# A change to a kernel

A Trainium2 kernel in raw Bass. Each change is traced through the code before it is run; then its result is given, and at the end why.

## The inputs

From the reference program:

~~~python
kernel_name = 'mk_cond_resid_d4_seqx_r2_4a7519'
~~~

The reference program's inputs, by name, type and shape:

~~~text
x: float32 [16, 512, 512]
cond_1024: float32 [16, 512]
itok_BxS_2_50255: int32 [16, 512]
L0_cond_conv_b: float32 [512]
L0_cond_Wp: float32 [512, 128]
L0_cond_bp: float32 [128]
L0_cond_Ws: float32 [512, 64]
L0_cond_bs: float32 [64]
L0_cond_A_log: float32 [64]
L0_cond_dt_log: float32 [64]
L0_cond_Wo: float32 [64, 512]
L0_cond_bo: float32 [512]
L1_cond_Wx: float32 [512, 2048]
L1_cond_Wh: float32 [512, 2048]
L1_cond_b: float32 [2048]
L2_cond_time_maa_k: float32 [512]
L2_cond_time_maa_r: float32 [512]
L2_cond_w_recept: float32 [512, 512]
L2_cond_w_key: float32 [16, 512, 1024]
L2_cond_w_value: float32 [16, 1024, 512]
~~~

## The kernel

This version passes the check below. Parts that the changes do not touch are left out, as marked.

~~~python
from contextlib import ExitStack
import concourse.bass as bass
from concourse import mybir
F32 = mybir.dt.float32
I32 = mybir.dt.int32
F32R = mybir.dt.float32r
ALU = mybir.AluOpType
ACT = mybir.ActivationFunctionType
AX = mybir.AxisListType
P = 128
B, T, D = 16, 512, 512
KD = D // P
H = 512
N_STATE = 64
TAPS = 16
# ... lines 16 to 18 left out
LSTEPS = 16
LTILE = LSTEPS * B
NLT = T // LSTEPS
HALO = (TAPS - 1) * B
WIN = HALO + LTILE
# ... lines 24 to 28 left out
HCOLS = 2 * P
NBLK = 4 * H // P
# ... lines 31 to 33 left out
class Carver:
    SLAB = 212800
    def __init__(self, nc, ctx):
        self.nc, self.top, self.last, self.made = nc, 0, 0, 0
        self.base = -(-nc.sbuf_base // 32) * 32
        ctx.enter_context(nc.sbuf_tensor("slab", [P, self.SLAB // 4], F32))
    def __call__(self, *shape, dt=F32, at=None):
# ... lines 41 to 43 left out
        self.last = self.top if at is None else at
        if at is None:
# ... lines 46 to 48 left out
        return self.nc.alloc_sbuf_tensor_at(f"buf{self.made}", [P, *shape], dt, offset=self.base + self.last)[:]
def build(nc, ins, out):
    x2_d = nc.dram_tensor("x2_scratch", (P, KD, B, T), F32, kind="Internal").ap()
    slot_d = nc.dram_tensor("slot_scratch", (NTOK,), I32, kind="Internal").ap()
    rows_d = nc.dram_tensor("expert_in_scratch", (E * CAP, D), F32, kind="Internal").ap()
    y_d = nc.dram_tensor("expert_out_scratch", (E * CAP + 1, D), F32, kind="Internal").ap()
    with ExitStack() as ctx:
        carve = Carver(nc, ctx)
        banks = [ctx.enter_context(nc.psum_tensor(f"bank{i}", [P, 512], F32)) for i in range(8)]
        ident = carve(P)
        cond = carve(KD, B)
        slot, place = carve(NTILE).bitcast(I32), carve(NTILE).bitcast(I32)
        keep = dict(ident=ident, cond=cond, slot=slot, place=place)
        base = carve.top
        recur_phase(nc, ctx, ins, carve, banks, keep, x2_d, slot_d, rows_d, y_d)
        carve.top = base
        expert_phase(nc, ctx, ins, carve, banks, keep, rows_d, y_d)
        carve.top = base
        finish_phase(nc, ctx, ins, carve, banks, keep, x2_d, y_d, out)
def recur_phase(nc, ctx, ins, carve, banks, keep, x2_d, slot_d, rows_d, y_d):
    ident, cond, slot, place = keep["ident"], keep["cond"], keep["slot"], keep["place"]
# ... lines 70 to 75 stand in the diff
    xw = [carve(LSTEPS, NBLK, B) for _ in range(2)]
    xw_at = carve.last - 4 * LSTEPS * NBLK * B
    window = carve(KD, WIN)
    center = carve(KD, LTILE)
    conv = carve(KD, LTILE)
    x1_hi, x1_lo = ([carve(KD, LTILE, dt=F32R) for _ in range(2)] for _ in range(2))
    stream = [carve(KD, B, 1 + LSTEPS) for _ in range(4)]
    zeros = carve(ZROWS * D, at=carve.last - 4 * KD * (B + LTILE))
    hist = carve(KD, LSTEPS * B)
    mix, rows = carve(KD, P), carve(D)
    wp, ws = carve(KD, 2 * N_STATE), carve(KD, N_STATE)
    wo_pair, wo_rest = carve(D, dt=F32R), carve(D, dt=F32R)
    bias, conv_b, maa_k, maa_last, maa_now = carve(NBLK), carve(KD), carve(KD), carve(KD), carve(KD)
    bp_b, bp_c, bs, a_log, dt_log = [carve(1)[0:N_STATE] for _ in range(5)]
    delta, decay = carve(1)[0:N_STATE], carve(1)[0:N_STATE]
    scratch = carve(8)[0:N_STATE]
    index = carve(1).bitcast(I32)
    decays = carve(B, LSTEPS)[0:N_STATE]
    c_gate, z_relu, z_abs = [carve(LTILE)[0:N_STATE] for _ in range(3)]
    drive, state = carve(B, LSTEPS)[0:N_STATE], carve(B, LSTEPS)[0:N_STATE]
    y = carve(LTILE)[0:N_STATE]
    y_pair, y_high = carve(LTILE, dt=F32R), carve(LTILE, dt=F32R)
    turned_g = [carve(8, 32) for _ in range(2)]
    wo = carve(D, at=carve.last - 4 * 8 * 32)
    pre = [carve(8, B) for _ in range(2)]
    gate = [carve(6, B) for _ in range(2)]
    gcand, cell, term_f, term_i, tanh_c = ([carve(2, B) for _ in range(2)] for _ in range(5))
    slot_i = carve(SEG).bitcast(I32)
    bo_rows, ones = mix.rearrange("p k n -> p (k n)"), rows[:, 0:LTILE]
    BO_HIGH, BO_LOW, OUT_ROWS = 64, 96, 97
    at = xw_at
    ids, hashed = carve(SEG, at=at).bitcast(I32), carve(SEG, at=at + 256).bitcast(I32)
# ... lines 108 to 114 stand in the diff
        (conv_b, ins["conv_b"]), (wp, ins["Wp"]), (ws, ins["Ws"]), (wo[0:N_STATE], ins["Wo"]),
        (wo[N_STATE:], ins["Wo"]), (bo_rows[BO_HIGH:BO_HIGH + 1], ins["bo"]), (bo_rows[BO_LOW:BO_LOW + 1], ins["bo"]), (bp_b, ins["bp"][0]), (bp_c, ins["bp"][1]), (bs, ins["bs"]),
        (a_log, ins["A_log"]), (dt_log, ins["dt_log"]), (maa_k, ins["maa_k"]), (bias, ins["b"])]
    small_loads = 16 * len(small)
    names = ["ids_landed", "cond_landed", "consts", "steps", "offsets_made", "slots_stored", "slots_landed",
             "small_landed", "wx_landed", "wh_landed", "zeros_made", "zero_stored", "wx_hi_ready", "wx_ready",
             "window_zeroed", "bufs_zeroed", "gate_zeroed", "rest_zeroed", "wo_high", "wo_ready", "y_ones", "y_made", "y_high_ready", "small_ready", "conv_done", "proj_part",
# ... lines 122 to 130 stand in the diff
    x_dram = ins["xT"]
    LOT, ENDS = 8, 4
    CONVS = KD * TAPS
    CONV_AT = [[0, 5, 10, 15, 18, 21, 24, 28, 32], [0, 5, 10, 13, 17, 20, 23, 27, 32]]
    PROJECT_AT, INPUTS_AT, PROJECT_NEXT_AT, OUTPUTS_AT = 1, (7, 14), 9, (10, 11)
    SOFT_AT, SCAN_AT, BLOCK_AT, SPLIT_AT, KEEP_X2_AT = 2, 4, (11, 12), (12, 13), (7, 15)
    SCALE_AT, MIX_AT, TURN_AT, ROWS_AT = (4, 9), (5, 10), (6, 13), (7, 14)
    LOW_AT = (13, 14)
    def tiles(eng, body):
        for n in range(ENDS):
            body(n, n // 2, n % 4, 4)
        with eng.Fori(1, (NLT - 2 * ENDS) // LOT + 1) as lot:
            for i in range(LOT):
                body(LOT * lot - (LOT - ENDS) + i, LOT // 2 * lot - (LOT - ENDS) // 2 + i // 2, i % 4, 4)
        for n in range(NLT - ENDS, NLT):
# ... lines 146 to 151 stand in the diff
        return slice(st * B, (st + 1) * B)
    with nc.Block() as block:
        @block.sync
        def _(sp):
            def load_center(m):
                if later(m, 1):
                    sp.wait_ge(s["x1_ready"], 2 * m)
# ... lines 159 to 179 stand in the diff
            src = slot_d.rearrange("(b c t) -> b t c", b=B, t=STEPS)
            for b in range(B):
                sp.dma_start(slot[b * STEPS:(b + 1) * STEPS, :], src[b], allow_slow_non_contiguous=True)\
                    .then_inc(s["slots_landed"], 16)
            sp.dma_start(place, slot_d.rearrange("(c p) -> p c", p=P), allow_slow_non_contiguous=True)\
                .then_inc(s["slots_landed"], 16)
            def tile(n, pair, four, ahead):
                if later(n, 1):
                    sp.wait_ge(s["x2_done"], 2 * n)
                    sp.sem_inc(s["sp_passed"], 1)
                    sp.dma_start(x2_d.rearrange("p c b t -> p (c b) t")[:, :, bass.ds((n - 1) * LSTEPS, LSTEPS)],
                                 stream[four - 1].rearrange("p c b t -> p (c b) t")[:, :, 1:])\
                        .then_inc(s["x2_stored"][(four + 1) % 2], 16)
                if ahead >= 4:
                    load_window(n + 4, 0)
                if ahead >= 3:
                    load_center(n + 3)
                if ahead >= 4:
                    load_window(n + 4, 1)
            tiles(sp, tile)
            sp.wait_ge(s["x2_done"], 2 * NLT)
            sp.dma_start(x2_d.rearrange("p c b t -> p (c b) t")[:, :, (NLT - 1) * LSTEPS:],
                         stream[3].rearrange("p c b t -> p (c b) t")[:, :, 1:])\
                .then_inc(s["x2_stored"][1], 16)
            for par in range(2):
                sp.wait_ge(s["x2_stored"][par], 16 * NLT // 2)
        @block.gpsimd
        def _(pool):
            g = nc.gpsimd
            g.memset(window[:, :, 0:HALO], 0.0).then_inc(s["window_zeroed"], 1)
            g.memset(ident, 0.0).then_inc(s["consts"], 1)
            g.memset(before, 0.0).then_inc(s["consts"], 1)
            g.memset(segment, 1.0).then_inc(s["consts"], 1)
            g.iota(expert_no, pattern=[[1, E], [0, SEG]], base=0, channel_multiplier=0,
                   allow_small_or_imprecise_dtypes=True).then_inc(s["consts"], 1)
            g.iota(slot_base, pattern=[[CAP, E], [0, SEG]], base=-1 - E * CAP, channel_multiplier=0,
                   allow_small_or_imprecise_dtypes=True).then_inc(s["consts"], 1)
            pool.wait_ge(s["consts"], 5)
            g.affine_select(out=ident, in_=ident, compare_op=ALU.not_equal, fill=1.0, base=0,
                            pattern=[[-1, P]], channel_multiplier=1).then_inc(s["consts"], 1)
            g.affine_select(out=before, in_=before, compare_op=ALU.is_ge, fill=1.0, base=0,
                            pattern=[[-1, P]], channel_multiplier=1).then_inc(s["consts"], 1)
            g.memset(segment[:, :, 0:1], 0.0).then_inc(s["consts"], 1)
# ... lines 223 to 228 left out
            pool.wait_ge(s["cond_landed"], 16)
            for hf in range(2):
                g.tensor_scalar(hist[:, two(hf), at_step(LSTEPS - 1)], cond[:, two(hf), :], 2.0, None, ALU.mult)\
                    .then_inc(s["h_ready"][hf], 1)
            g.memset(zeros, 0.0).then_inc(s["zeros_made"], 1)
            def scatter(m, u):
                r = 2 * m + u
                if later(m, 1) or u:
                    pool.wait_ge(s["scattered"], 16 * r)
                    pool.sem_inc(s["pool_passed"], 1)
                g.tensor_copy(index, slot[:, r:r + 1] if isinstance(r, int) else slot[:, bass.ds(r, 1)])\
                    .then_inc(s["index_ready"], 1)
                pool.wait_ge(s["index_ready"], r + 1)
                pool.wait_ge(s["rows_ready"], r + 1)
                pool.sem_inc(s["pool_passed"], 1)
                g.indirect_dma_start(out=rows_d, out_offset=bass.IndirectOffsetOnAxis(ap=index, axis=0),
                                     in_=rows, in_offset=None, bounds_check=E * CAP - 1,
                                     oob_is_err=False).then_inc(s["scattered"], 16)
            pool.wait_ge(s["zeros_made"], 1)
            pool.wait_ge(s["wh_landed"], 16)
# ... lines 249 to 252 left out
            g.tensor_scalar(stream[0][:, :, :, 0], cond, 2.0, None, ALU.mult).then_inc(s["halo_ready"], 1)
            def tile(n, pair, four, ahead):
                if later(n, 1):
                    pool.wait_ge(s["x2_done"], 2 * n)
                    pool.sem_inc(s["pool_passed"], 1)
                    g.tensor_copy(stream[four][:, :, :, 0], stream[four - 1][:, :, :, LSTEPS])\
                        .then_inc(s["halo_ready"], 1)
                    if isinstance(n, int) and n == 1:
                        pool.wait_ge(s["zero_stored"], 16 * (E * CAP // (ZROWS * P) + 1))
                        pool.wait_ge(s["slots_landed"], 16 * (B + 1))
                    for u in range(2):
                        scatter(n - 1, u)
            tiles(pool, tile)
            for u in range(2):
                scatter(NLT - 1, u)
            pool.wait_ge(s["scattered"], 16 * 2 * NLT)
        @block.tensor
# ... lines 270 to 288 stand in the diff
                if later(m, 1):
                    pe.wait_ge(s["x1_ready"], 2 * m - 1 + q)
                if q == 1 and later(m, 3):
                    pe.wait_ge(s["rows_ready"], 2 * (m - 3) + 1)
                for k in (2 * q, 2 * q + 1):
                    part = out_ps[q][:, (k - 2 * q) * LTILE:(k - 2 * q + 1) * LTILE]
                    mm(part, wo_pair[:, k * P:(k + 1) * P], y_pair, start=True, stop=False)
                    last = mm(part, wo_rest[0:OUT_ROWS, k * P:(k + 1) * P], y_high[0:OUT_ROWS], start=False, stop=True)
                last.then_inc(s["out_done"], 1)
            def turn_rows(m, u):
                r = 2 * m + u
                if later(m, 1) or u:
                    pe.wait_ge(s["rows_ready"], r)
                pe.wait_ge(s["mixed"], KD * (r + 1))
                for k in range(KD):
                    last = nc.tensor.transpose(rows_ps[:, k * P:(k + 1) * P], mix[:, k, :], ident)
                last.then_inc(s["rows_turned"], 1)
            def input_products(m, par, q):
                if q == 0:
                    pe.wait_ge(s["x1_split"], 2 * (m + 1))
                if later(m, 1) or q >= 2:
                    pe.wait_ge(s["xw_ready"], NBLK * m + q - 1)
                cols = slice(q * P, (q + 1) * P)
                for k in range(KD):
                    last = split_products(nc, xw_ps[q % 2][:, 0:LTILE], (wx_hi[:, k, cols], wx_lo[:, k, cols]),
                                          (x1_hi[par][:, k, :], x1_lo[par][:, k, :]), k == 0, k == KD - 1)
                last.then_inc(s["xw_summed"], 1)
            def recur(hf, ks, slot_at):
                for k in ks:
                    for j in range(KD):
                        last = mm(gate_ps[hf][32 * j:32 * j + B, 0:HCOLS], hist[:, k, at_step(slot_at)],
                                  wh[:, k, j * GCOLS + hf * HCOLS:j * GCOLS + (hf + 1) * HCOLS], start=k == 0,
                                  stop=k == KD - 1, skip_group_check=True)
                return last
            pe.wait_ge(s["consts"], 8)
            pe.wait_ge(s["steps"], 6)
            nc.tensor.matmul(psum_off[:, 0:E], before, count[:, :, SEG - 1], start=True,
                             stop=True).then_inc(s["offsets_made"], 1)
# ... lines 327 to 347 stand in the diff
            pe.wait_ge(s["wh_landed"], 16)
            pe.wait_ge(s["gate_zeroed"], 2)
            pe.wait_ge(s["h_ready"][0], 1)
            for hf in range(2):
                recur(hf, (0, 1), LSTEPS - 1)
            def tile(n, pair, four, ahead):
                for st in range(LSTEPS):
                    t = LSTEPS * n + st
                    pe.wait_ge(s["h_ready"][1], t + 1)
                    for hf in range(2):
                        recur(hf, (2, 3), (st - 1) % LSTEPS).then_inc(s["g_done"][hf], 1)
                    if ahead >= 1:
                        input_products(n + 1, (four + 1) % 2, st)
                    if ahead >= 2 and st == PROJECT_AT:
                        project(n + 2, 1)
                    if later(n, 1) and st in TURN_AT:
# ... lines 364 to 367 left out
                    if ahead >= 3 and st in INPUTS_AT:
                        inputs(n + 3, INPUTS_AT.index(st))
                    if ahead >= 2 and st in OUTPUTS_AT:
                        outputs(n + 2, OUTPUTS_AT.index(st))
                    if ahead >= 3 and st == PROJECT_NEXT_AT:
                        project(n + 3, 0)
                    if not (ahead == 0 and st == LSTEPS - 1):
                        pe.wait_ge(s["h_ready"][0], t + 2)
                        pe.wait_ge(s["turned"][1], t + 1)
# ... lines 377 to 382 left out
        def _(act):
            a = nc.scalar.activation
            def soft_first(m):
                act.wait_ge(s["proj_part"], 2 * m + 2)
                if later(m, 1):
                    act.wait_ge(s["y_made"], m)
                a(c_gate, proj_ps[N_STATE:2 * N_STATE, :], ACT.Tanh, bias=bp_c).then_inc(s["gate_c_ready"], 1)
                a(z_relu, proj_ps[0:N_STATE, :], ACT.Relu, bias=bp_b)
                a(z_abs, proj_ps[0:N_STATE, :], ACT.Abs, bias=bp_b).then_inc(s["soft_abs"], 1)
                act.wait_ge(s["soft_abs"], m + 1)
                a(z_abs, z_abs, ACT.Exp, scale=-1.0).then_inc(s["soft_exp"], 1)
            def soft_last(m):
                act.wait_ge(s["soft_exp"], m + 3)
                a(z_abs, z_abs, ACT.Ln, bias=1.0).then_inc(s["soft_ready"], 1)
            def state_high(m):
# ... lines 398 to 400 left out
                a(y_pair[0:N_STATE], y, ACT.Copy).then_inc(s["y_high_ready"], 1)
                a(y_high[0:N_STATE], y, ACT.Copy).then_inc(s["y_high_ready"], 1)
            def split_high(m, four, q):
                act.wait_ge(s["x1_ready"], 2 * m + q + 1)
                if later(m, 2):
                    act.wait_ge(s["xw_summed"], NBLK * (m - 1))
                a(x1_hi[four % 2][:, two(q), :].rearrange("p k (b t) -> p (k b) t", b=B),
                  stream[four][:, two(q), :, 1:].rearrange("p k b t -> p (k b) t"), ACT.Copy)\
                    .then_inc(s["x1_hi_ready"], 1)
            def keep_inputs(m, par, q):
                act.wait_ge(s["xw_summed"], NBLK * m + q + 1)
                a(xw[par][:, :, q, :], xw_ps[q % 2][:, 0:LTILE].rearrange("p (b t) -> p t b", b=B), ACT.Identity,
                  bias=bias[:, q:q + 1], scale=0.5).then_inc(s["xw_ready"], 1)
            def weigh_last(m, four, u):
                r = 2 * m + u
                if later(m, 1) or u:
                    act.wait_ge(s["rows_turned"], r)
                if not later(m, 1):
                    act.wait_ge(s["share_ready"], 2)
                act.wait_ge(s["halo_ready"], m + 1)
                act.wait_ge(s["x2_done"], r + 1)
                for k in range(KD):
                    a(mix[:, k, :].rearrange("p (b t) -> p b t", b=B), stream[four][:, k, :, 8 * u:8 * u + 8],
                      ACT.Copy, scale=maa_last[:, k:k + 1])\
                        .then_inc(s["weighed"], 1)
            def keep_rows(m, u):
                r = 2 * m + u
                act.wait_ge(s["rows_turned"], r + 1)
                if later(m, 1) or u:
                    act.wait_ge(s["scattered"], 16 * r)
                a(rows, rows_ps[:, :], ACT.Copy).then_inc(s["rows_ready"], 1)
            act.dma_start(ids, ins["ids"]).then_inc(s["ids_landed"], 16)
            act.wait_ge(s["rest_zeroed"], 1)
# ... lines 434 to 440 stand in the diff
            a(wo_pair, wo, ACT.Copy, scale=2.0).then_inc(s["wo_high"], 1)
            a(wo_rest[N_STATE:], bo_rows[N_STATE:], ACT.Copy, scale=2.0).then_inc(s["wo_high"], 1)
            for i, src in enumerate((dt_log, a_log)):
                a(scratch[:, i:i + 1], src, ACT.Abs).then_inc(s["small_ready"], 1)
            act.wait_ge(s["small_ready"], 2)
            for i in range(2):
                a(scratch[:, i:i + 1], scratch[:, i:i + 1], ACT.Exp, scale=-1.0).then_inc(s["soft_exp"], 1)
# ... lines 448 to 466 stand in the diff
                for st in range(LSTEPS):
                    t1 = LSTEPS * n + st + 1
                    for hf in range(2):
                        act.wait_ge(s["pre_ready"][hf], t1)
                        a(gate[hf], pre[hf][:, 0:6, :], ACT.Tanh, scale=0.5).then_inc(s["ifo_ready"][hf], 1)
                        a(gcand[hf], pre[hf][:, 6:8, :], ACT.Tanh).then_inc(s["g_ready"][hf], 1)
                        act.wait_ge(s["c_ready"][hf], t1)
                        a(tanh_c[hf], cell[hf], ACT.Tanh, scale=0.5).then_inc(s["tc_ready"][hf], 1)
                    if ahead >= 1:
                        keep_inputs(n + 1, (four + 1) % 2, st)
                    if ahead >= 2 and st == SOFT_AT:
                        soft_first(n + 2)
                    if ahead >= 2 and st == SOFT_AT + 1:
                        soft_last(n + 2)
                    if ahead >= 2 and st == SCAN_AT + 4:
                        state_high(n + 2)
                    if ahead >= 2 and st in SPLIT_AT:
                        split_high(n + 2, (four + 2) % 4, SPLIT_AT.index(st))
                    if later(n, 1) and st in SCALE_AT:
                        weigh_last(n - 1, (four - 1) % 4, SCALE_AT.index(st))
                    if later(n, 1) and st in ROWS_AT:
                        keep_rows(n - 1, ROWS_AT.index(st))
            tiles(act, tile)
            for u in range(2):
                weigh_last(NLT - 1, 3, u)
                keep_rows(NLT - 1, u)
        @block.vector
        def _(dve):
# ... lines 495 to 502 stand in the diff
                    i, k = o // 2, 2 * q + o % 2
                    src = window[:, k, i * B:i * B + LTILE]
                    if i == 0:
# ... lines 506 to 512 stand in the diff
            def add_soft(m):
                dve.wait_ge(s["soft_ready"], m + 1)
                v.tensor_tensor(z_relu, z_relu, z_abs, ALU.add).then_inc(s["bt_ready"], 1)
            def drive_of(m):
                dve.wait_ge(s["bt_ready"], m + 1)
                dve.wait_ge(s["u_part"], 2 * m + 2)
                v.scalar_tensor_tensor(out=drive.rearrange("p b t -> p t b"),
                                       in0=u_ps.rearrange("p (t b) -> p t b", b=B),
                                       scalar=bs, in1=z_relu.rearrange("p (t b) -> p t b", b=B), op0=ALU.add,
                                       op1=ALU.mult).then_inc(s["drive_ready"], 1)
            def scan(m):
                dve.wait_ge(s["drive_ready"], m + 1)
                v.scalar_tensor_tensor(out=drive[:, :, 0], in0=state[:, :, LSTEPS - 1], scalar=decay,
                                       in1=drive[:, :, 0], op0=ALU.mult, op1=ALU.add).then_inc(s["carry_added"], 1)
                dve.wait_ge(s["carry_added"], m + 1)
                v.tensor_tensor_scan(state.rearrange("p b t -> p (b t)"), decays.rearrange("p b t -> p (b t)"),
# ... lines 529 to 544 left out
            def add_block(m, pair, four, q):
                dve.wait_ge(s["center_landed"], 16 * (m + 1))
                dve.wait_ge(s["out_done"], 2 * m + q + 1)
                if q == 0 and isinstance(m, int) and m == 2:
                    dve.wait_ge(s["zero_stored"], 16 * (E * CAP // (ZROWS * P) + 1))
                if q == 0 and later(m, 4):
                    dve.wait_ge(s["x2_stored"][four % 2], 16 * (pair - 1))
                    dve.wait_ge(s["mixed"], 2 * KD * (m - 3))
                    dve.wait_ge(s["halo_ready"], m - 2)
                v.scalar_tensor_tensor(out=stream[four][:, two(q), :, 1:].rearrange("p k b t -> p (k b) t"),
                                       in0=center[:, two(q), :].rearrange("p k (b t) -> p (k b) t", b=B), scalar=2.0,
# ... lines 556 to 562 left out
            def split_low(m, four, q):
                dve.wait_ge(s["x1_hi_ready"], 2 * m + q + 1)
                v.tensor_tensor(x1_lo[four % 2][:, two(q), :].rearrange("p k (b t) -> p (k b) t", b=B),
                                stream[four][:, two(q), :, 1:].rearrange("p k b t -> p (k b) t"),
                                x1_hi[four % 2][:, two(q), :].bitcast(F32).rearrange("p k (b t) -> p (k b) t", b=B),
# ... lines 568 to 577 left out
            def turn(t1, hf):
                dve.wait_ge(s["g_done"][hf], t1)
                v.transpose(turned_g[hf].rearrange("p g b -> p (g b)"), gate_ps[hf][:, 0:HCOLS])\
                    .then_inc(s["turned"][hf], 1)
            def add_inputs(t1, hf, par, st):
                dve.wait_ge(s["turned"][hf], t1)
                v.scalar_tensor_tensor(out=pre[hf], in0=turned_g[hf][:, :, 0:B], scalar=0.5,
                                       in1=xw[par][:, st, 8 * hf:8 * hf + 8, :], op0=ALU.mult,
                                       op1=ALU.add).then_inc(s["pre_ready"][hf], 1)
            def new_cell(t1, hf):
                dve.wait_ge(s["ifo_ready"][hf], t1)
                v.scalar_tensor_tensor(out=term_f[hf], in0=gate[hf][:, 2:4, :], scalar=1.0, in1=cell[hf], op0=ALU.add,
                                       op1=ALU.mult).then_inc(s["terms_ready"][hf], 1)
                dve.wait_ge(s["g_ready"][hf], t1)
                v.scalar_tensor_tensor(out=term_i[hf], in0=gate[hf][:, 0:2, :], scalar=1.0, in1=gcand[hf], op0=ALU.add,
                                       op1=ALU.mult).then_inc(s["terms_ready"][hf], 1)
                dve.wait_ge(s["terms_ready"][hf], 2 * t1)
                v.scalar_tensor_tensor(out=cell[hf], in0=term_f[hf], scalar=0.5, in1=term_i[hf], op0=ALU.mult,
                                       op1=ALU.add).then_inc(s["c_ready"][hf], 1)
            def new_hidden(t1, hf, st):
                dve.wait_ge(s["tc_ready"][hf], t1)
                v.scalar_tensor_tensor(out=hist[:, two(hf), at_step(st)], in0=gate[hf][:, 4:6, :], scalar=1.0,
# ... lines 600 to 613 left out
            dve.wait_ge(consts, 8)
# ... lines 615 to 642 left out
            dve.wait_ge(s["cond_landed"], 16)
            dve.wait_ge(s["window_zeroed"], 1)
            for q in range(2):
                convolve(0, q, 0, CONVS // 2)
# ... lines 647 to 656 left out
            v.tensor_scalar(decay, scratch[:, 3:4], -1.0, 1.0, ALU.mult, ALU.add).then_inc(s["small_ready"], 1)
            dve.wait_ge(s["small_ready"], 8)
            dve.wait_ge(s["bufs_zeroed"], 5)
            flat = decays.rearrange("p b t -> p (b t)")
            v.tensor_scalar(flat, flat, decay, None, ALU.mult).then_inc(s["small_ready"], 1)
            dve.wait_ge(s["small_ready"], 9)
            def split_wx(k):
                dve.wait_ge(s["wx_hi_ready"], k + 1)
                v.tensor_tensor(wx_lo[:, k, :], wx_raw[:, k, :], wx_hi[:, k, :].bitcast(F32),
                                ALU.subtract).then_inc(s["wx_ready"], 1)
            for k in range(2):
                split_wx(k)
            for i in range(5):
                state_part(0, i)
            for k in range(2, KD):
                split_wx(k)
            for q in range(2):
# ... lines 674 to 681 stand in the diff
            for q in range(2):
                add_block(1, 0, 1, q)
            for q in range(2):
                split_low(1, 1, q)
            convolve(2, 1, 0, CONVS // 2)
            def tile(n, pair, four, ahead):
                for st in range(LSTEPS):
                    t1 = LSTEPS * n + st + 1
                    q = st // 8
                    first, last = CONV_AT[q][st % 8:st % 8 + 2] if ahead >= 3 else (0, 0)
                    turn(t1, 0)
                    if st == 0:
                        dve.wait_ge(s["xw_ready"], NBLK * (n + 1))
                    add_inputs(t1, 0, four % 2, st)
                    turn(t1, 1)
                    new_cell(t1, 0)
                    add_inputs(t1, 1, four % 2, st)
                    new_hidden(t1, 0, st)
                    if last > first:
                        convolve(n + 3, q, first, first + 1)
                    new_cell(t1, 1)
                    if last > first:
                        convolve(n + 3, q, first + 1, first + 2)
                    new_hidden(t1, 1, st)
                    if last > first:
                        convolve(n + 3, q, first + 2, last)
# ... lines 708 to 720 left out
def split_products(nc, out, left, right, first, last):
    nc.tensor.matmul(out, left[0], right[0], start=first, stop=False)
    nc.tensor.matmul(out, left[0], right[1], start=False, stop=False)
    return nc.tensor.matmul(out, left[1], right[0], start=False, stop=last)
def expert_phase(nc, ctx, ins, carve, banks, keep, rows_d, y_d):
    ident = keep["ident"]
# ... lines 727 to 737 left out
    t_ps, h_ps, y_ps = banks[0:2], banks[2:6], banks[6:8]
    names = ["turned", "xT_hi_ready", "xT_ready", "h_summed", "relu_ready", "square_ready", "hid_hi_ready",
# ... lines 740 to 752 left out
    def later(e, n):
        return not (isinstance(e, int) and e < n)
    def is_last(e):
        return isinstance(e, int) and e == E - 1
    with nc.Block() as block:
        @block.sync
        def _(sp):
            def load_rows(e, par):
                if later(e, 2):
                    sp.wait_ge(s["turned"], KD * (e - 1))
                src = rows_d[bass.ds(e * CAP, CAP), :].rearrange("(a p) d -> p a d", p=P)
                sp.dma_start(rows[par], src).then_inc(landed[par], 16)
            load_rows(0, 0)
            def one(e, par):
                if later(e, 1):
                    sp.wait_ge(s["wk_ready"], KD * e)
                sp.dma_start(wk_raw, ins["wk"][:, bass.ds(e * KD, KD), :]).then_inc(s["wk_landed"], 16)
                if not is_last(e):
                    load_rows(e + 1, 1 - par)
                if later(e, 1):
                    sp.wait_ge(s["wv_ready"], KF * e)
                sp.dma_start(wv_raw, ins["wv"][:, bass.ds(e * KF, KF), :]).then_inc(s["wv_landed"], 16)
            experts(sp, one)
# ... lines 776 to 785 left out
        def _(pe):
            def turn(e, par, k):
                pe.wait_ge(landed[par], 16 * (e // 2 + 1) if isinstance(e, int) else 8 * (e - par) + 16)
                if later(e, 1) or k >= 2:
                    pe.wait_ge(s["xT_ready"], KD * e + k - 1)
                for a in range(NS):
                    last = nc.tensor.transpose(t_ps[k % 2][:, a * P:(a + 1) * P],
                                               rows[par][:, a, k * P:(k + 1) * P], ident)
                last.then_inc(s["turned"], 1)
            for k in range(KD):
                turn(0, 0, k)
            def one(e, par):
                pe.wait_ge(s["xT_ready"], KD * (e + 1))
                for f in range(KF):
# ... lines 800 to 802 left out
                    for k in range(KD):
                        if f == 0:
                            pe.wait_ge(s["wk_ready"], KD * e + k + 1)
                        last = split_products(nc, h_ps[f % 4][:, :], (wk_hi[:, k, cols], wk_lo[:, k, cols]),
                                              (xT_hi[par][:, k, :], xT_lo[par][:, k, :]), k == 0, k == KD - 1)
                    last.then_inc(s["h_summed"], 1)
                    if f >= TURN_FROM and f < TURN_FROM + KD and not is_last(e):
                        turn(e + 1, 1 - par, f - TURN_FROM)
                for a in range(NS):
# ... lines 812 to 814 left out
                    for f in range(KF):
# ... lines 816 to 818 left out
                        last = split_products(nc, y_ps[a % 2][:, :], (hid_hi[:, f, cols], hid_lo[:, f, cols]),
                                              (wv_hi[:, f, :], wv_lo[:, f, :]), f == 0, f == KF - 1)
                    last.then_inc(s["y_summed"], 1)
            experts(pe, one)
        @block.scalar
        def _(act):
            def split_wk(e):
# ... lines 826 to 828 left out
                for k in range(KD):
                    nc.scalar.activation(wk_hi[:, k, :], wk_raw[:, k, :], ACT.Copy).then_inc(s["wk_hi_ready"], 1)
            split_wk(0)
            def one(e, par):
# ... lines 833 to 835 left out
                for f in range(KF):
# ... lines 837 to 844 left out
                    nc.scalar.activation(wv_hi[:, f, :], wv_raw[:, f, :], ACT.Copy).then_inc(s["wv_hi_ready"], 1)
                if not is_last(e):
                    split_wk(e + 1)
                for a in range(NS):
# ... lines 849 to 853 left out
                    nc.scalar.activation(y[a % 2], y_ps[a % 2][:, :], ACT.Copy).then_inc(s["y_ready"], 1)
            experts(act, one)
        @block.vector
        def _(dve):
            v = nc.vector
            def split_x(e, par, k):
                dve.wait_ge(s["turned"], KD * e + k + 1)
# ... lines 861 to 889 left out
def finish_phase(nc, ctx, ins, carve, banks, keep, x2_d, y_d, out):
    ident, cond, place = keep["ident"], keep["cond"], keep["place"]
    RING, NC = 6, T // P
# ... lines 893 to 908 left out
    r_ps, t_ps, pi = banks[0:2], banks[2:6], banks[6:8]
    names = ["maa_landed", "weights_landed", "halo_ready", "share_ready", "weighed", "xr_ready",
             "r_summed", "gate_ready", "turned",
# ... lines 912 to 921 left out
    with nc.Block() as block:
        @block.sync
        def _(sp):
            def load(i):
                if i >= RING:
                    sp.wait_ge(s["final_ready"], i - RING + 1)
                sp.dma_start(stream[i % RING][:, :, 1:], x2_d[:, :, i, :]).then_inc(landed[i % RING], 16)
            sp.dma_start(maa_r, ins["maa_r"]).then_inc(s["maa_landed"], 16)
            load(0)
            sp.dma_start(wr, ins["wr"]).then_inc(s["weights_landed"], 16)
            for i in range(1, RING):
                if i >= 3:
                    sp.wait_ge(s["weighed"], KD * (i - 2))
                load(i)
            for i in range(B):
                sp.wait_ge(s["final_ready"], i + 1)
                sp.dma_start(out.rearrange("p (k b t) -> p k b t", k=KD, b=B)[:, :, i, :], final).then_inc(stored, 16)
                if i + RING < B:
                    load(i + RING)
            sp.wait_ge(stored, 16 * B)
        @block.gpsimd
        def _(pool):
            g = nc.gpsimd
            def gather(i):
                for c in range(NC):
                    if i >= 2:
                        pool.wait_ge(s["turned"], KD * (i - 1))
                        pool.sem_inc(s["halo_passed"], 1)
                    at = NC * i + c
                    g.indirect_dma_start(out=rows[i % 2][c], out_offset=None, in_=y_d,
                                         in_offset=bass.IndirectOffsetOnAxis(ap=place[:, at:at + 1], axis=0)
# ... lines 953 to 960 left out
            g.iota(places, pattern=[[1, T + 1]], base=0, channel_multiplier=0,
# ... lines 962 to 978 left out
        def _(pe):
            def receptance(i):
                pe.wait_ge(s["xr_ready"], KD * (i + 1))
                for m in range(KD):
                    if i >= 1 or m >= 2:
                        pe.wait_ge(s["gate_ready"], KD * i + m - 1)
                    for k in range(KD):
                        last = nc.tensor.matmul(r_ps[m % 2][:, 0:T], wr[:, k, m * P:(m + 1) * P], xr[i % 2][:, k, :],
                                                start=k == 0, stop=k == KD - 1)
                    last.then_inc(s["r_summed"], 1)
            def turn(i):
                for c in range(NC):
                    pe.wait_ge(gathered[NC * (i % 2) + c], 16 * (i // 2 + 1))
                for k in range(KD):
                    if i >= 1:
                        pe.wait_ge(s["gated_ready"], KD * (i - 1) + k + 1)
                    for c in range(NC):
                        last = nc.tensor.transpose(t_ps[k][:, c * P:(c + 1) * P],
                                                   rows[i % 2][c][:, k * P:(k + 1) * P], ident)
                    last.then_inc(s["turned"], 1)
# ... lines 999 to 1010 left out
        def _(act):
            a = nc.scalar.activation
            def weigh_last(i):
                act.wait_ge(landed[i % RING], 16 * (i // RING + 1))
                act.wait_ge(s["halo_ready"], i + 1)
                for k in range(KD):
                    if i >= 1:
                        act.wait_ge(s["xr_ready"], KD * (i - 1) + k + 1)
                    a(weighed[:, k, :], stream[i % RING][:, k, 0:T], ACT.Copy, scale=maa_last[:, k:k + 1])\
                        .then_inc(s["weighed"], 1)
            def open_gate(i, first, last):
                for m in range(first, last):
# ... lines 1023 to 1025 left out
                    a(gate[i % 2][:, m, :], r_ps[m % 2][:, 0:T], ACT.Tanh, scale=0.5).then_inc(s["gate_ready"], 1)
# ... lines 1027 to 1033 left out
            def exponent(i):
                act.wait_ge(s["inv_ready"], i + 1)
                for k in range(KD):
                    if i >= 1 or k >= 2:
                        act.wait_ge(s["cum_ready"], KD * i + k - 1)
                    a(pi[k % 2][:, 0:T], ax[i % 2][:, k, 0:T], ACT.Exp, scale=column(inv, i, k),
                      accum_out=column(pi_sum, i, k)).then_inc(s["pi_ready"], 1)
            def take_sides(i):
# ... lines 1042 to 1044 left out
                for k in range(KD):
                    a(side[:, k, :], cum[i % 2][:, k, :], ACT.Sign, scale=-BELOW_ONE, bias=column(limit, i, k),
# ... lines 1047 to 1069 left out
        def _(dve):
# ... lines 1071 to 1078 left out
            def combine(i):
                for k in range(KD):
                    u = KD * i + k
                    dve.wait_ge(s["gate_ready"], u + 1)
                    dve.wait_ge(s["turned"], u + 1)
# ... lines 1084 to 1147 left out
def kernel(**inputs):
# ... lines 1149 to 1151 left out
    a = {k: _np.asarray(v) for k, v in inputs.items()}
# ... lines 1153 to 1162 left out
    arrays = {
# ... lines 1164 to 1167 left out
        "Wh": spread(row_gates(a["L1_cond_Wh"])), "Wx": spread(column_gates(a["L1_cond_Wx"])),
        "b": column_gates(a["L1_cond_b"]).reshape(NBLK, P).T,
        "Wp": spread(a["L0_cond_Wp"]), "Ws": spread(a["L0_cond_Ws"]), "Wo": spread(a["L0_cond_Wo"], 1),
        "conv_b": spread(a["L0_cond_conv_b"]), "bo": spread(a["L0_cond_bo"]), "bp": a["L0_cond_bp"],
# ... lines 1172 to 1179 left out
    ins = {k: nc.dram_tensor("in_" + k, v.shape, mybir.dt.from_np(v.dtype), kind="ExternalInput").ap()
           for k, v in arrays.items()}
    for k in ("xT", "xB"):
        ins[k] = ins[k].rearrange("c p n -> p c n")
    for k in ("condT", "Wh", "Wx", "Wp", "Ws", "wr", "wk", "wv"):
        ins[k] = ins[k].rearrange("(k p) n -> p k n", p=P)
    ins["bo"] = ins["bo"].rearrange("(o n) -> o n", o=1)
    for k in ("conv_b", "maa_k", "maa_r"):
        ins[k] = ins[k].rearrange("(k p) -> p k", p=P)
    for k in ("bs", "A_log", "dt_log"):
        ins[k] = ins[k].rearrange("(p o) -> p o", o=1)
    ins["bp"] = ins["bp"].rearrange("(h p o) -> h p o", h=2, o=1)
    out = nc.dram_tensor("out_0", (P, KD * B * T), F32, kind="ExternalOutput").ap()
    with nc.allow_non_contiguous_dma(reason="a few per-feature parameter columns"):
        build(nc, ins, out)
# ... lines 1195 to 1197 left out
~~~

## The check

Each version is built for the chip and then run in the instruction-level simulator with its race detector on. The run must end, and the outputs must be finite and agree with the reference within bounds. A version can fail by a data race, a semaphore race, a deadlock, NaN or inf, wrong values, a read of memory that it has not written, or a refusal by the build. The simulator fills memory that was never written with NaN and refuses most reads of bytes that still belong to an earlier tile.

## Change 1, to the kernel above

~~~diff
--- before.py
+++ after.py
@@ -70,6 +70,7 @@
     taps = cond
     SEG = NTOK // P
     wh = carve(KD, 4 * H)
+    diag = carve(TAPS * KD, P, at=carve.last)
     wx_lo = carve(KD, 4 * H, dt=F32R)
     wx_raw = carve(KD, 4 * H, at=carve.last)
     wx_hi = carve(KD, 4 * H, dt=F32R)
@@ -108,7 +109,9 @@
     expert, slot_f = carve(SEG, at=at + 512), carve(SEG, at=at + 768)
     before, offset = carve(P, at=at + 1024), carve(E, at=at + 1536)
     expert_no, slot_base, onehot, segment, count = (carve(E, SEG, at=at + 2048 + 4096 * i) for i in range(5))
+    window1 = carve(KD, WIN, at=at + 2048 + 4096 * 5)
     gate_ps, xw_ps = banks[0:2], banks[2:4]
+    conv_ps = [banks[2 + k // 2][:, k % 2 * LTILE:(k % 2 + 1) * LTILE] for k in range(KD)]
     proj_ps, u_ps = banks[4][:, 0:LTILE], banks[5][0:N_STATE, 0:LTILE]
     out_ps, rows_ps, psum_off = banks[6:8], banks[7], banks[7]
     small = [
@@ -122,9 +125,9 @@
              "u_part", "gate_c_ready", "soft_abs", "soft_exp", "soft_ready", "bt_ready", "drive_ready",
              "carry_added", "state_ready", "y_ready", "out_done", "x1_ready", "x1_hi_ready", "x1_split",
              "xw_summed", "xw_ready", "x2_done", "halo_ready", "share_ready", "weighed", "mixed",
-             "rows_turned", "rows_ready", "index_ready", "scattered", "pool_passed", "sp_passed", "center_landed"]
+             "rows_turned", "rows_ready", "index_ready", "diag_ready", "conv1_summed", "conv1_ready", "scattered", "pool_passed", "sp_passed", "center_landed"]
     s = {n: ctx.enter_context(nc.semaphore("rc_" + n)) for n in names}
-    halves = ["window_landed", "x2_stored", "g_done", "turned", "pre_ready", "ifo_ready", "g_ready", "terms_ready",
+    halves = ["window_landed", "window1_landed", "x2_stored", "g_done", "turned", "pre_ready", "ifo_ready", "g_ready", "terms_ready",
               "c_ready", "tc_ready", "h_ready"]
     for n in halves:
         s[n] = [ctx.enter_context(nc.semaphore(f"rc_{n}{i}")) for i in range(2)]
@@ -146,6 +149,8 @@
             body(n, n // 2, n % 4, min(4, NLT - 1 - n))
     def later(n, first):
         return not (isinstance(n, int) and n < first)
+    def by_vector(m):
+        return m if isinstance(m, int) and m == 0 else m - 1
     def two(q):
         return slice(2 * q, 2 * q + 2)
     def at_step(st):
@@ -159,21 +164,25 @@
                     sp.sem_inc(s["sp_passed"], 1)
                 sp.dma_start(center, ins["xB"][:, :, bass.ds(m * LTILE, LTILE)]).then_inc(s["center_landed"], 16)
             def load_window(m, q):
-                sp.wait_ge(s["conv_done"], CONVS * (m - 1) + CONVS // 2 * (q + 1))
+                sp.wait_ge(s["conv_done"], CONVS * (m - 2) + CONVS // 2 * (q + 1))
                 sp.sem_inc(s["sp_passed"], 1)
-                sp.wait_ge(s["u_part"], 2 * (m - 1) + q + 1)
+                sp.wait_ge(s["u_part"], q + 1 if isinstance(m, int) and m == 2 else 2 * (m - 1) + q + 1)
                 sp.sem_inc(s["sp_passed"], 1)
                 sp.dma_start(window[:, two(q), :], x_dram[:, two(q), bass.ds(m * LTILE - HALO, WIN)])\
                     .then_inc(s["window_landed"][q], 16)
             sp.dma_start(cond, ins["condT"]).then_inc(s["cond_landed"], 16)
             for q in range(2):
                 sp.dma_start(window[:, two(q), HALO:], x_dram[:, two(q), 0:LTILE]).then_inc(s["window_landed"][q], 16)
+            for q in range(2):
+                sp.dma_start(window1[:, two(q), :], x_dram[:, two(q), LTILE - HALO:2 * LTILE])\
+                    .then_inc(s["window1_landed"][q], 16)
             load_center(0)
-            for m in range(1, 4):
-                for q in range(2):
-                    load_window(m, q)
-                if m < 3:
-                    load_center(m)
+            for q in range(2):
+                load_window(2, q)
+            for m in range(1, 3):
+                load_center(m)
+            for q in range(2):
+                load_window(3, q)
             sp.wait_ge(s["steps"], 13)
             sp.dma_start(slot_d.rearrange("(p i) -> p i", p=P), slot_i).then_inc(s["slots_stored"], 16)
             sp.wait_ge(s["slots_stored"], 16)
@@ -270,19 +279,34 @@
         def _(pe):
             mm = nc.tensor.matmul
             def project(m, q):
-                pe.wait_ge(s["conv_done"], CONVS * m + CONVS // 2 * (q + 1))
+                if isinstance(m, int) and m == 1:
+                    pe.wait_ge(s["conv1_ready"], 2 * (q + 1))
+                else:
+                    pe.wait_ge(s["conv_done"], CONVS * by_vector(m) + CONVS // 2 * (q + 1))
                 if q == 0 and later(m, 1):
                     pe.wait_ge(s["soft_abs"], m)
                 for k in (2 * q, 2 * q + 1):
                     last = mm(proj_ps, wp[:, k, :], conv[:, k, :], start=k == 0, stop=k == KD - 1)
                 last.then_inc(s["proj_part"], 1)
             def inputs(m, q):
-                pe.wait_ge(s["window_landed"][q], 16 * (m + 1))
+                second = isinstance(m, int) and m == 1
+                if second:
+                    pe.wait_ge(s["window1_landed"][q], 16)
+                else:
+                    pe.wait_ge(s["window_landed"][q], 16 * (by_vector(m) + 1))
                 if q == 0 and later(m, 1):
                     pe.wait_ge(s["drive_ready"], m)
                 for k in (2 * q, 2 * q + 1):
-                    last = mm(u_ps, ws[:, k, :], window[:, k, HALO:], start=k == 0, stop=k == KD - 1)
+                    last = mm(u_ps, ws[:, k, :], (window1 if second else window)[:, k, HALO:], start=k == 0,
+                              stop=k == KD - 1)
                 last.then_inc(s["u_part"], 1)
+            def convolve1(k):
+                pe.wait_ge(s["window1_landed"][k // 2], 16)
+                for i in range(TAPS):
+                    pe.wait_ge(s["diag_ready"], TAPS * k + i + 1)
+                    last = mm(conv_ps[k], diag[:, TAPS * k + i, :], window1[:, k, i * B:i * B + LTILE],
+                              start=i == 0, stop=i == TAPS - 1)
+                last.then_inc(s["conv1_summed"], 1)
             def outputs(m, q):
                 pe.wait_ge(s["y_high_ready"], 2 * m + 2)
                 pe.wait_ge(s["y_ready"], m + 1)
@@ -327,21 +351,29 @@
             pe.wait_ge(s["small_landed"], small_loads)
             pe.wait_ge(s["y_ones"], 1)
             pe.wait_ge(s["wo_ready"], 2)
-            for q in range(2):
-                project(0, q)
-                inputs(0, q)
+            convolve1(0)
+            project(0, 0)
+            inputs(0, 0)
+            convolve1(1)
+            convolve1(2)
+            project(0, 1)
+            inputs(0, 1)
+            convolve1(3)
             pe.wait_ge(s["steps"], 7)
             for q in range(2):
                 outputs(0, q)
             for q in range(2):
                 inputs(1, q)
+            for q in range(2):
+                project(1, q)
             pe.wait_ge(s["wx_ready"], KD)
-            for q in range(NBLK):
+            pe.wait_ge(s["conv1_ready"], KD)
+            for q in range(NBLK // 2):
                 input_products(0, 0, q)
             for q in range(2):
-                project(1, q)
-            for q in range(2):
                 outputs(1, q)
+            for q in range(NBLK // 2, NBLK):
+                input_products(0, 0, q)
             for q in range(2):
                 inputs(2, q)
             project(2, 0)
@@ -434,7 +466,6 @@
             for dst, src in small:
                 act.dma_start(dst, src).then_inc(s["small_landed"], 16)
             act.dma_start(wx_raw, ins["Wx"]).then_inc(s["wx_landed"], 16)
-            act.dma_start(wh, ins["Wh"]).then_inc(s["wh_landed"], 16)
             act.wait_ge(s["small_landed"], small_loads)
             act.wait_ge(s["rest_zeroed"], 2)
             a(y_high[N_STATE:], ones[N_STATE:], ACT.Copy).then_inc(s["y_ones"], 1)
@@ -448,19 +479,31 @@
             act.wait_ge(s["soft_exp"], 2)
             for i in range(2):
                 a(scratch[:, i:i + 1], scratch[:, i:i + 1], ACT.Ln, bias=1.0).then_inc(s["small_ready"], 1)
+            act.wait_ge(s["consts"], 8)
+            act.wait_ge(s["cond_landed"], 16)
+            for k in range(KD):
+                for i in range(TAPS):
+                    a(diag[:, TAPS * k + i, :], ident, ACT.Copy, scale=taps[:, k, i:i + 1]).then_inc(s["diag_ready"], 1)
             act.wait_ge(s["wx_landed"], 16)
             for k in range(KD):
                 a(wx_hi[:, k, :], wx_raw[:, k, :], ACT.Copy).then_inc(s["wx_hi_ready"], 1)
             soft_first(0)
             soft_last(0)
             state_high(0)
+            act.wait_ge(s["proj_part"], 2)
+            for k in range(KD):
+                act.wait_ge(s["conv1_summed"], k // 2 * 2 + 2)
+                a(conv[:, k, :], conv_ps[k], ACT.Identity, bias=conv_b[:, k:k + 1]).then_inc(s["conv1_ready"], 1)
+            act.dma_start(wh, ins["Wh"]).then_inc(s["wh_landed"], 16)
             for q in range(2):
                 split_high(0, 0, q)
-            for q in range(NBLK):
-                keep_inputs(0, 0, q)
             soft_first(1)
             soft_last(1)
+            for q in range(NBLK // 2 - 2):
+                keep_inputs(0, 0, q)
             state_high(1)
+            for q in range(NBLK // 2 - 2, NBLK):
+                keep_inputs(0, 0, q)
             for q in range(2):
                 split_high(1, 1, q)
             def tile(n, pair, four, ahead):
@@ -495,8 +538,9 @@
             v = nc.vector
             steps, consts = s["steps"], s["consts"]
             def convolve(m, q, first, last):
+                base = CONVS * by_vector(m) + CONVS // 2 * q
                 if first == 0:
-                    dve.wait_ge(s["window_landed"][q], 16 * (m + 1))
+                    dve.wait_ge(s["window_landed"][q], 16 * (by_vector(m) + 1))
                     if later(m, 1):
                         dve.wait_ge(s["proj_part"], 2 * (m - 1) + q + 1)
                 for o in range(first, last):
@@ -506,7 +550,7 @@
                         v.tensor_scalar(conv[:, k, :], src, taps[:, k, 0:1], conv_b[:, k:k + 1], ALU.mult,
                                         ALU.add).then_inc(s["conv_done"], 1)
                     else:
-                        dve.wait_ge(s["conv_done"], CONVS * m + CONVS // 2 * q + o - 1)
+                        dve.wait_ge(s["conv_done"], base + o - 1)
                         v.scalar_tensor_tensor(out=conv[:, k, :], in0=src, scalar=taps[:, k, i:i + 1],
                                                in1=conv[:, k, :], op0=ALU.mult,
                                                op1=ALU.add).then_inc(s["conv_done"], 1)
@@ -674,8 +718,6 @@
                 add_block(0, 0, 0, q)
             for q in range(2):
                 split_low(0, 0, q)
-            for q in range(2):
-                convolve(1, q, 0, CONVS // 2)
             convolve(2, 0, 0, CONVS // 2)
             for i in range(5):
                 state_part(1, i)
~~~

### Trace

1. The diff, hunk by hunk.
- `diag` is carved at `wh`'s address.
- `window1` is carved inside the xw region. `conv_ps` takes four half banks in banks 2 and 3.
- `diag_ready`, `conv1_summed`, `conv1_ready` and the pair `window1_landed` are added.
- `by_vector` renumbers `conv_done` and `window_landed`, because tile 1 leaves the Vector path.
- SP: `load_window` has new targets. Tile 1 goes to `window1`, and the prologue loads are reordered.
- PE: `project` and `inputs` special-case m == 1. `convolve1` is added and the prologue reordered.
- ACT: the `wh` load moves late. The diag builds and conv copies are added. `keep_inputs(0)` is split 6 + 10 around `state_high(1)`.
- DVE: `convolve` uses `base`, and `convolve(1, ...)` goes.

2. Spaces. `wh` has 4·2048 = 8192 floats and `diag` has 64·128 = 8192, so they cover the same bytes. The next carve, `wx_lo`, is an ordinary one, so `wx_raw` still takes `wx_lo`'s place. Each xw buffer is 16·16·16·4 = 16384 bytes, so the pair ends at xw_at + 32768. `window1` starts at 2048 + 20480 = 22528 and needs 4·496·4 = 7936, ending at 30464. It lies in xw[1], past `count` (18432 to 22528 at the printed stride). There is no growth.

3. Can xw[1] be written while `window1` is read? Its first visible writer is `keep_inputs(1, 1, 0)` in tile 0, which waits for `xw_summed` of 17. PE issues that product after `inputs(1, *)` and every `convolve1`. The Trainium skill's TensorE page says matmuls start and complete in program order, so that count covers the window1 reads.

4. Can the `wh` DMA overwrite live `diag`? ACT issues it after the conv copy loop, whose k = 2 wait is `2 // 2 * 2 + 2` = 4. Four `conv1_summed` mean all 64 diag matmuls finished, and each had waited for its `diag_ready` (1 to 64), so the diag writes are ordered too. PE's `recur` still has `pe.wait_ge(s["wh_landed"], 16)`.

5. Who writes what `diag` is built from? `ident` is complete at `consts` 8 (five, then three) and `taps` is `cond`, complete at `cond_landed` 16. ACT now waits for both. Copy with a per-partition scale is the form `weigh_last` uses. A diagonal matrix transposed is itself, so the matmul gives tap times shifted window. `conv_b` is added by Identity with bias, after ACT's earlier `small_landed` wait. The operands are F32 on both sides, as in `project`.

6. PSUM. Bank 2 holds k = 0, 1 and bank 3 holds k = 2, 3, each column half one group. Does the start of k = 1 spoil k = 0? Group 0 has ended by then, and the skill's PSUM page says first_mm clears bits, not data, so columns 0:256 keep their sums. ACT reads bank 2 after count 2, when PE may only be in bank 3 or banks 4 and 5, and bank 3 after count 4. `input_products(0, 0, 0)` reuses bank 2 only after `pe.wait_ge(s["conv1_ready"], KD)`. No bank is shared at once.

7. The `conv` buffer. ACT writes it after `proj_part` 2, so both halves of `project(0)` are read. `project(1, q)` waits for `conv1_ready` 2 and 4. DVE's `convolve(2, q)` waits for `proj_part` 3 and 4, after those reads. Ordered in both directions.

8. Renumbered counts.
- Window loads are m = 0, 2, 3, landing at 16, 32, 48. `convolve(2)` waits 16·2 and `convolve(3)` waits 16·3.
- `load_window(2, q)` waits `conv_done` 32(q+1) and `u_part` q+1. The increments come in order (0,0), (0,1), (1,0), (1,1), so q+1 names `inputs(0, q)`.
- `load_window(3, q)` waits `conv_done` 96 and 128, and `u_part` 5 and 6: tile 2's convolution and inputs.
- Tile n = 10: `load_window(14, 0)` waits 64·12 + 32 = 800, and `convolve(13, 0)` spans 769 to 800. It fits.
- Last load, m = 31: 64·29 + 32(q+1), which is tile 30's halves. `convolve(31)` waits for the window at 16·31, and there are 31 loads. `base + o - 1` uses the same origin.
Only one load per half is in flight, so no wait can be met by a later load's increments.

9. Does the prologue deadlock? PE does `convolve1(0)`, `project(0, 0)` and so on. These need window1 (issued by SP before any blocking wait in the printed order), the diag builds and `convolve(0)`. `outputs(0)` needs `state_high(0)`, which ACT reaches before the conv copies. ACT's copies need `proj_part` 2 and four sums, all ahead of `outputs(0)` on PE. `project(1)` then has its `conv1_ready`, and `soft_abs` 1 from `soft_first(0)`.

10. The interleave. PE's products q = 0 to 7: q = 7 waits for `xw_ready` 6. ACT reaches its six keeps after `split_high(0)`, `soft_first(1)` and `soft_last(1)`. These need `x1_ready` 2, `proj_part` 4 and `y_made` 1, and `soft_exp` 4 = two scratch increments plus two calls. `x1_ready` needs `out_done` 2, already issued. Six keeps need six sums, so PE ends q = 7. `outputs(1)` waits for `y_high_ready` 4 from `state_high(1)`, next on ACT. DVE gets to `state_part(1)` through `convolve(2, 0)`, which needs window 2 and `proj_part` 3, both available. Product 8 then waits for `xw_ready` 7, and ACT's keep 6 follows `state_high(1)`. No cycle. The omitted bodies of `state_part` and `state_high` are not judged.

11. SP order: window 2, centers 1 and 2, window 3. Center 1 waits for `x1_ready` 2. Center 2 waits for 4, from `add_block(1)`, which needs center 1 and `outputs(1)`. DVE runs it before `convolve(2, 1)`. Window 3's first half needs `convolve(2, 0)` and `inputs(2, 0)`, and its second half needs `convolve(2, 1)`. Its first users come in tile 0, so nothing waits backwards. `load_center(2)` overwrites only after both `add_block(1)` halves.

12. Does the late `wh_landed` stall Pool? Pool waits there after making `h_ready` and `zeros`. Of ACT's own waits on the path to the load, Pool raises only `consts`, issued earlier. `add_block(2)` still waits for `zero_stored`.

13. Removed work. The dropped `convolve(1)` took its waits on window 1 and `proj_part` 1 and 2. The first is now `window1_landed` on PE, the second ACT's `proj_part` 2. The riskiest access is the `wh` DMA over `diag`, closed by `act.wait_ge(s["conv1_summed"], k // 2 * 2 + 2)` at k = 2. No fault was found in the printed lines, and the forecast is a pass.

Verdict before the run: it passes the check (chance of passing: 86 in 100).

### Result

The version passed the check. It also gave the right result on a Trainium2 chip.

## Why change 1 passed

A near version failed with a data race:

~~~text
PsumBankConflict: PSUM bank conflict (core 0): Activation READ(bank3) and the earlier PE WRITE(bank3) both use PSUM bank 3, partitions 0-31, and nothing orders them: the earlier instruction is PE instruction #73 and engine Activation is only synchronized with PE instructions through #57.
Prior Instruction I-1362 :  PE Matmult wait:S[rc_diag_ready]>=64 out=[dt.float32@bank3_set+256:[[512, 128], [1, 256]]] in=[dt.float32@buf83_131_set+1728:[[1984, 128], [1, 256]], dt.float32@buf6_54_set+8064:[[8192, 128], [1, 128]]] start_tensor_calc=False stop_tensor_calc=True tile_size=(128, 128) tile_position=(0, 0)  update:S[rc_conv1_summed]++1
[cut]
~~~

From that version to this one:

~~~diff
--- before.py
+++ after.py
@@ -493,5 +493,5 @@
             act.wait_ge(s["proj_part"], 2)
             for k in range(KD):
-                act.wait_ge(s["conv1_summed"], k + 1)
+                act.wait_ge(s["conv1_summed"], k // 2 * 2 + 2)
                 a(conv[:, k, :], conv_ps[k], ACT.Identity, bias=conv_b[:, k:k + 1]).then_inc(s["conv1_ready"], 1)
             act.dma_start(wh, ins["Wh"]).then_inc(s["wh_landed"], 16)
~~~

The weakest place is `conv_ps`, which puts `k` = 0 and 1 in bank 2 and `k` = 2 and 3 in bank 3. A copy of one half can meet PE's write of the other half. The deciding rule, on the Trainium skill's PSUM page, is that two engines must not access one bank and quadrant at once, even in disjoint columns.

`act.wait_ge(s["conv1_summed"], k // 2 * 2 + 2)` asks for 2, 2, 4, 4, so both groups of a bank are finished before either half is read. TensorE completes matmuls in program order, so the counts name finished groups.

The near version waited `k + 1`. Its message names a PE write at `bank3_set+256` with `diag_ready` 64, the last matmul of `convolve1(3)`. The Activation read is likely the copy of `conv_ps[2]`, allowed at count 3; the copy of `conv_ps[3]` already waited for 4.

Bank 2 was safe even there: `act.wait_ge(s["proj_part"], 2)` covers `project(0, 1)`, which PE issues after `convolve1(1)` and `convolve1(2)`. The next writers of banks 2 and 3, `input_products(0, 0, 0)` and `input_products(0, 0, 1)`, follow `pe.wait_ge(s["conv1_ready"], KD)`.

The trace in hindsight. The forecast was right. Step 6 decided it: ACT reads bank 2 after count 2 and bank 3 after count 4.

Step 6 has one false phrase: "PE may only be in bank 3 or banks 4 and 5". PE may also have reached `outputs(0)`, which writes `out_ps`, banks 6 and 7; still no clash with bank 2.

Step 13 picks the `wh` DMA as the riskiest access. The line it quotes was tested by the near run for the bank 3 conflict; the `wh` load was behind a wait of 4 at `k` = 3 in both versions.

Step 12's "only `consts`" rests on left-out lines, since the writer of `rest_zeroed` is not printed. The pass settles the deadlock doubts of steps 9 to 12 in the simulator, and the chip run gave the right result.

To carry over. When two accumulation groups are packed into column halves of one PSUM bank and another engine drains them, check that each drain waits for every group in that bank that PE is not held back from writing until the drain has finished, not only for the group it reads.
